# A change to a kernel

A Trainium2 kernel in raw Bass. Each change is traced through the code before it is run; then its result is given, and at the end why.

## The inputs

From the reference program:

~~~python
kernel_name = 'mk_decoder_postln_d2_seqx_r4_49c775'
~~~

The reference program's inputs, by name, type and shape:

~~~text
x: float32 [16, 128, 256]
ctx_1024: float32 [16, 128, 256]
L0_attn_w1_w: float32 [256, 256]
L0_attn_w1_b: float32 [256]
L0_attn_v1_w: float32 [256, 256]
L0_attn_v1_b: float32 [256]
L0_attn_w2_w: float32 [256, 256]
L0_attn_w2_b: float32 [256]
L0_attn_conv_w: float32 [256, 1, 3]
L0_attn_A: float32 [256, 16]
L0_attn_B_ssm: float32 [256, 16]
L0_attn_C_ssm: float32 [256, 16]
L0_attn_D_ssm: float32 [256]
L0_xattn_Wq: float32 [256, 256]
L0_xattn_Wk: float32 [256, 256]
L0_xattn_Wv: float32 [256, 256]
L0_xattn_Wo: float32 [256, 256]
L0_xattn_bo: float32 [256]
L0_ffn_Wr: float32 [256, 16]
L0_ffn_br: float32 [16]
L0_ffn_W1: float32 [16, 256, 1024]
L0_ffn_b1: float32 [16, 1024]
L0_ffn_W2: float32 [16, 1024, 256]
L0_ffn_b2: float32 [16, 256]
L1_attn_ln1_g: float32 [256]
L1_attn_ln1_b: float32 [256]
L1_attn_Wk: float32 [256, 256]
L1_attn_Wv: float32 [256, 256]
L1_attn_Wr: float32 [256, 256]
L1_attn_Wo: float32 [256, 256]
L1_attn_time_decay: float32 [256]
L1_attn_time_first: float32 [256]
L1_attn_mix_k: float32 [256]
L1_attn_mix_v: float32 [256]
L1_attn_mix_r: float32 [256]
L1_attn_ln2_g: float32 [256]
L1_attn_ln2_b: float32 [256]
L1_attn_Wfk: float32 [256, 1024]
L1_attn_Wfv: float32 [1024, 256]
L1_attn_Wfr: float32 [256, 256]
L1_xattn_gamma_x: float32 [256]
L1_xattn_beta_x: float32 [256]
L1_xattn_gamma_l: float32 [256]
L1_xattn_beta_l: float32 [256]
L1_xattn_Wq: float32 [256, 512]
L1_xattn_Wkv: float32 [256, 1024]
L1_xattn_Wo: float32 [512, 256]
L1_ffn_gate_weight: float32 [32, 256]
L1_ffn_gate_bias: float32 [32]
L1_ffn_w_gate: float32 [32, 256, 128]
L1_ffn_w_up: float32 [32, 256, 128]
L1_ffn_w_down: float32 [32, 128, 256]
L1_ffn_shared_w_gate: float32 [256, 128]
L1_ffn_shared_w_up: float32 [256, 128]
L1_ffn_shared_w_down: float32 [128, 256]
L1_ffn_anchor_w_gate: float32 [16, 256, 64]
L1_ffn_anchor_w_up: float32 [16, 256, 64]
L1_ffn_anchor_w_down: float32 [16, 64, 256]
~~~

## The kernel

This version passes the check below. Parts that the changes do not touch are left out, as marked.

~~~python
from collections import deque
from contextlib import ExitStack, contextmanager
import numpy as np
import concourse.bass as bass
from concourse import mybir
ALU = mybir.AluOpType
ACT = mybir.ActivationFunctionType
AX = mybir.AxisListType
F32 = mybir.dt.float32
F16 = mybir.dt.float16
I32 = mybir.dt.int32
U32 = mybir.dt.uint32
NBT = 16
UNITS = ((0, 4), (4, 4), (8, 3), (11, 2), (13, 2), (15, 1))
ROOMS = (0, 0, 0, 1, 0, 2)
D = 256
EPS = 1e-5
NT0 = 47
NT1 = 127
NTA = 32
LIKELY0 = 41
LIKELY1 = 114
ROW0 = 2048 + 2048 + 8
ROW1 = 256 + 256 + 256
ROWX = 258
YS = 128 * (NT1 + NTA)
ROWA = 128 + 128 + 256
PIECES = ((("w1", 256), ("v1", 256), ("w2", 256)),
# ... lines 29 to 32 left out
WCOLS = {}
WIDTH = []
# ... lines 35 to 40 left out
VEC = ["w1_b", "v1_b", "cw0", "cw1", "cw2", "Dss", "g1", "b1", "td", "tf", "mk", "mv", "mr", "g2", "b2",
       "gx", "bx", "gl", "bl"]
CST = {}
# ... lines 44 to 48 left out
NC = _at
ROWS = ["w2_b", "bo", "br", "gb"]
class Engine:
    def __init__(self, sem, chained):
        self.q, self.sem, self.n, self.seen, self.chained = [], sem, 0, {}, chained
    def wait(self, *handles):
        for sem, value in handles:
            if self.seen.get(id(sem), 0) < value:
                self.seen[id(sem)] = value
                self.q.append((sem, value))
    def __call__(self, fn, *a, w=(), sig=True, free=False, **kw):
        self.wait(*w)
        if self.chained and self.n and not free:
            self.wait((self.sem, self.n))
        if sig:
            self.n += 1
            self.q.append((fn, a, kw, self.sem, 1))
        else:
            self.q.append((fn, a, kw, None, 0))
        return (self.sem, self.n)
    def dma(self, fn, out, in_, lane, w=(), **kw):
        self.wait(*w)
        if lane.n:
            self.wait((lane.sem, lane.n))
        lane.n += 16
        self.q.append((fn, (out, in_), kw, lane.sem, 16))
        return (lane.sem, lane.n)
    def gather(self, fn, out, src, idx, lane, w=()):
        self.wait(*w)
        if lane.n:
            self.wait((lane.sem, lane.n))
        lane.n += 16
        self.q.append((fn, (out, None, src, bass.IndirectOffsetOnAxis(ap=idx, axis=0)), {}, lane.sem, 16))
        return (lane.sem, lane.n)
    def scatter(self, fn, dst, idx, src, lane, w=()):
        self.wait(*w)
        if lane.n:
            self.wait((lane.sem, lane.n))
        lane.n += 16
        self.q.append((fn, (dst, bass.IndirectOffsetOnAxis(ap=idx, axis=0), src, None), {}, lane.sem, 16))
        return (lane.sem, lane.n)
    def dma_at(self, index, most, size, out, src, lane, w=()):
        self.wait(*w)
        if lane.n:
            self.wait((lane.sem, lane.n))
        lane.n += 16
        def run(eng):
            at = eng.value_load(index, min_val=0, max_val=most)
            eng.dma_start(out, src[bass.ds(at * size, size), :]).then_inc(lane.sem, 16)
        self.q.append((run,))
        return (lane.sem, lane.n)
    def copy_at(self, index, most, size, out, src, w=()):
        self.wait(*w)
        self.n += 1
        def run(eng):
            at = eng.value_load(index, min_val=0, max_val=most)
            eng.tensor_copy(out, src[:, bass.ds(at * size, size)]).then_inc(self.sem, 1)
        self.q.append((run,))
        return (self.sem, self.n)
    def emit(self, eng, q=None):
        for item in self.q if q is None else q:
            if len(item) == 1:
                item[0](eng)
            elif len(item) == 2:
                eng.wait_ge(item[0], item[1])
            elif len(item) == 6:
                count, least, most, body, had, gets = item
                at = eng.value_load(count, min_val=0, max_val=most)
# ... lines 117 to 129 left out
    def __init__(self, sem):
        self.sem, self.n = sem, 0
class Slots:
    def __init__(self, items):
        self.q = deque((i, ()) for i in items)
    def get(self):
        return self.q.popleft()
    def put(self, item, *handles):
        self.q.append((item, handles))
def pipeline(items, every=1):
    live, items, n = [], deque(items), 0
    while items or live:
        if items and n % every == 0:
            live.append(items.popleft())
        live = [g for g in live if next(g, "end") != "end"]
        n += 1
def build(nc, ins, out):
    with ExitStack() as ctx:
        nsem = [0]
        def sem():
            nsem[0] += 1
            return ctx.enter_context(nc.semaphore(f"s{nsem[0]}"))
        T = Engine(sem(), False)
        V = Engine(sem(), True)
        A = Engine(sem(), False)
        G = Engine(sem(), True)
        S = Engine(sem(), False)
        v, a, p, t, s = nc.vector, nc.scalar, nc.gpsimd, nc.tensor, nc.sync
        arena = ctx.enter_context(nc.sbuf_tensor("arena", [128, 53200], F32))
        top, limit = [0], [53200]
        banks = [ctx.enter_context(nc.psum_tensor(f"bank{i}", [128, 512], F32)) for i in range(8)]
        def alloc(n):
            at = top[0]
            top[0] += (n + 15) // 16 * 16
            assert top[0] <= limit[0], top[0]
            return arena[:, at:at + n]
        def view(ap, off, dims, p0=0, p1=128):
            base = ap[p0:p1, off:off + 1]
            return bass.AP(tensor=base.tensor, offset=base.offset, ap=[list(base.ap[0])] + [list(d) for d in dims])
        def barrier():
            marks = [(e.sem, e.n) for e in (T, V, A, G)]
            for e in (T, V, A, G, S):
                e.wait(*marks)
        def mm(o, l, r, start, stop, w=(), sig=False):
            return T(t.matmul, o, l, r, start=start, stop=stop, w=w, sig=sig, skip_group_check=True)
        def tr(o, i, idn, w=(), sig=False):
            return T(t.transpose, o, i, idn, w=w, sig=sig)
        @contextmanager
        def where_more(count, least, most, h):
            engines = (T, V, A, G, S)
            outer = []
            for e in engines:
                e.wait(h)
                outer.append((e.q, e.n, dict(e.seen)))
                e.q = []
            yield
            for e, (q, n, seen) in zip(engines, outer):
                q.append((count, least, most, e.q, n, e.n - n))
                e.q, e.seen = q, seen
        def sbc(e, n):
            return e[:, n:n + 1]
        X = alloc(16 * D)
        XT = alloc(2 * 2048)
        vec = alloc(2 * len(VEC))
        cst = alloc(NC)
        rows = alloc(D * len(ROWS))
        abc = alloc(96)
        wo2_at = top[0]
# ... lines 198 to 209 left out
        def wcol(name, kc, c0=0, n=None):
            i, at, width = WCOLS[name]
            n = width if n is None else n
            return W[i][:, kc * WIDTH[i] + at + c0:kc * WIDTH[i] + at + c0 + n]
        def vcol(name, kc):
            i = 2 * VEC.index(name) + kc
            return vec[:, i:i + 1]
        def cc(name, i=0, n=None):
            at, width = CST[name]
            return cst[:, at + i:at + i + (width - i if n is None else n)]
        def row(name, dims, n=0):
            return view(rows, D * ROWS.index(name) + n, dims)
# ... lines 222 to 224 left out
        def load_w(i):
            return S.dma(s.dma_start, view(W[i], 0, [[WIDTH[i], 2], [1, WIDTH[i]]]), ins[f"w{i}"].rearrange("(k p) n -> p k n", p=128), Lane(sem()))
        h_abc = S.dma(s.dma_start, abc[:, 0:96], ins["abc"], Lane(sem()))
        h_vec = S.dma(s.dma_start, vec[:, 0:2 * len(VEC)], ins["vec"], Lane(sem()))
        h_cst = S.dma(s.dma_start, cst, ins["cst"], Lane(sem()))
        h_x, h_w = [], [None] * 5
# ... lines 231 to 238 left out
        def bank(i):
            return banks[i][:, :]
# ... lines 241 to 272 left out
        def scaled(src, r, dst, nb, w):
            A.wait(*w)
            for b in range(nb):
                h = A(a.activation, dst(b), src(b), ACT.Copy, scale=r[:, b:b + 1])
            return h
        def to_feature(src, w, nb=4, nk=2):
            got = []
            for kc in range(nk):
                bk, bw = ps.get()
                T.wait(*w, *bw)
                for b in range(nb):
                    h = tr(bank(bk)[:, b * 128:(b + 1) * 128], src(b, kc), ident, sig=(b == nb - 1))
                got.append((kc, bk, h))
            return got
        top[0] = marks[0]
        P = alloc(4096)
        tmpA = alloc(32)
        K = alloc(2 * 256)
# ... lines 291 to 296 left out
        kd = nc.dram_tensor("kd", [256, 256], F32, kind="Internal").ap()
# ... lines 298 to 322 left out
        def load_toeplitz(q):
            tb, tw = mP.get()
            got = []
            for m in range(2):
                src = bass.AP(tensor=kd.tensor, offset=(128 * m + 16 * q) * 256 + 64, ap=[[1, 64], [256, 16], [1, 128]])
                got.append(S.dma(s.dma_start, view(tb, 0, [[128, 16], [1, 128]], 64 * m, 64 * m + 64), src, lanes[(2 * q + m) % 10], w=[h_kd, *tw]))
            return tb, got
# ... lines 330 to 461 left out
        OH = held[:, 736:992].bitcast(F16)
        xd0 = nc.dram_tensor("xd0", [2048, 256], F32, kind="Internal").ap()
# ... lines 464 to 466 left out
        V(v.memset, none, 0.0, free=True)
        xs1 = nc.dram_tensor("xs1", [(32 * 17 + 1) * 128, ROWX], F32, kind="Internal").ap()
        xsa = nc.dram_tensor("xsa", [(16 * 17 + 1) * 128, ROWX], F32, kind="Internal").ap()
        ys1 = nc.dram_tensor("ys1", [YS + 7 * 2048, 256], F32, kind="Internal").ap()
        fills = deque([(xsa, 2176 * e, 2176) for e in range(16)] + [(xs1, 2176 * e, 2176) for e in range(32)] + [(xsa, 16 * 2176, 128), (xs1, 32 * 2176, 128)])
        ys0 = nc.dram_tensor("ys0", [NT0 * 128, 256], F32, kind="Internal").ap()
# ... lines 473 to 475 left out
        def fill_zeros(src, width, w):
            if fills:
                dst, at, n = fills.popleft()
                k = n // 128 * ROWX // width
                to = bass.AP(tensor=dst.tensor, offset=at * ROWX, ap=[[k * width, 128], [width, k], [1, width]])
                h_fill.append(S.dma(s.dma_start, to, view(src, 0, [[0, k], [1, width]]), fl[len(h_fill) % 3], w=[w]))
        ctxb = Slots([alloc(1024) for _ in range(2)])
        cT = Slots([alloc(1024) for _ in range(2)])
# ... lines 484 to 492 left out
        cnd = nc.dram_tensor("cnd", [2048, 256], F32, kind="Internal").ap()
# ... lines 494 to 506 left out
        def softmax_block(bk, h, nh, nk, m, mo):
            V(v.tensor_reduce, m[:, mo:mo + nh], view(bank(bk), 0, [[nk, nh], [1, nk]]), AX.X, ALU.max, w=[h], free=True)
            b1, bw = sb.get()
            h = V(v.tensor_tensor, view(b1, 0, [[nk, nh], [1, nk]]), view(bank(bk), 0, [[nk, nh], [1, nk]]), view(m, mo, [[1, nh], [0, nk]]), ALU.subtract, w=bw)
            ps.put(bk, h)
            yield
            h = A(a.activation, b1, b1, ACT.Exp, w=[h])
            return b1, h
        def turn_block(b1, h):
            bk, bw = ps.get()
            T.wait(h, *bw)
            for j in range(4):
                h = tr(bank(bk)[:, j * 128:(j + 1) * 128], b1[:, j * 128:(j + 1) * 128], ident, sig=(j == 3))
            sb.put(b1, h)
            b2, bw = pt.get()
            h = A(a.activation, b2, bank(bk), ACT.Copy, w=[h, *bw])
            ps.put(bk, h)
            return b2, h
        C = [dict() for _ in range(4)]
        def xrow(g):
            return lambda b: X[:, (4 * g + b) * 256:(4 * g + b) * 256 + 256]
        def load_c(g):
            cb, cw = ctxb.get()
            C[g]["ctx"] = cb, S.dma(s.dma_start, view(cb, 0, [[256, 4], [1, 256]]), cv[g], clane[g % 2], w=cw)
# ... lines 531 to 579 left out
        def norm_c(g):
            cb, hc = C[g]["ctx"]
            nb, w = cnb.get()
            V.wait(hc)
            h = yield from layernorm(lambda b: cb[:, b * 256:(b + 1) * 256], lambda b: nb[:, b * 256:(b + 1) * 256], 4, w=w, act=True)
            ctxb.put(cb, h, C[g]["turned"])
            if g + 2 < 4:
                load_c(g + 2)
            yield
            h_cn.append(S.dma(s.dma_start, cnd[512 * g:512 * g + 512, :].rearrange("(b t) f -> t b f", b=4), view(nb, 0, [[256, 4], [1, 256]]), nlane, w=[h]))
            cnb.put(nb, h_cn[-1])
            yield
        def parts(g, b):
            q, k = C[g]["q"], C[g]["k"]
            keys = [[k[32 * r:32 * r + 32, m * 512 + b * 128:m * 512 + b * 128 + 128] for r in range(4)] for m in range(2)]
            ques = [[q[32 * r:32 * r + 32, j * 512 + b * 128:j * 512 + b * 128 + 128] for r in range(4)] for j in range(4)]
            return keys, ques
        def four():
            got = [ps.get() for _ in range(4)]
            for _, bw in got:
                T.wait(*bw)
            return [i for i, _ in got]
# ... lines 602 to 616 left out
        def turned_max(m, hm):
            bk, bw = ps.get()
            h = tr(bank(bk)[:, 0:128], m, ident, w=[hm, *bw], sig=True)
            mq.put(m, h)
            mt, w = mT.get()
            hm = A(a.activation, mt, bank(bk)[:, 0:128], ACT.Copy, w=[h, *w])
            ps.put(bk, hm)
            return mt, hm
# ... lines 625 to 670 left out
        def logits(c0, nb, name, E, hx):
            for kc, bk, h in to_feature(lambda b, kc: X[:, (c0 + b) * 256 + kc * 128:(c0 + b) * 256 + kc * 128 + 128], [hx], nb):
                h = A(a.activation, XT[:, kc * 2048 + c0 * 128:kc * 2048 + (c0 + nb) * 128], bank(bk)[:, 0:128 * nb], ACT.Copy, w=[h])
                ps.put(bk, h)
            yield
            bk, bw = ps.get()
            T.wait(h, *bw)
            for b in range(nb):
                c = c0 + b
                for kc in range(2):
                    h = mm(bank(bk)[:, b * E:b * E + E], XT[:, kc * 2048 + c * 128:kc * 2048 + c * 128 + 128], wcol(name, kc), kc == 0, kc == 1, sig=(b == nb - 1 and kc == 1))
            return bk, h
# ... lines 683 to 726 left out
        def nothing():
            yield
        for g in range(2):
            load_c(g)
        for _ in pre_c(0):
            pass
        pre, post, es, slot = None, None, None, [0]
        def fill():
            if post:
                next(post, None)
            if pre and slot[0] % 3 != 2:
                next(pre, None)
            if slot[0] % 3 == 2:
                next(norm, None)
            slot[0] += 1
# ... lines 742 to 763 left out
        for _ in post:
            pass
        for _ in post_c(3):
# ... lines 767 to 832 left out
            def products(c, b, lo, hi, h, h0):
                T.wait(h, h0)
                for kk in range(KK):
                    h = mm(bank(bk)[:, 0:NT], view(lo, kk, [[KK, 128]]), view(hi, kk, [[KK, NT]]), c == 0 and kk == 0, c == 15 and kk == KK - 1, sig=True)
                bufs.put(b, h)
                return h
# ... lines 839 to 854 left out
        GT = XT[:, 0:2048]
# ... lines 856 to 858 left out
        for _ in route(16, 2, NT0, OH, h, alloc, alloc, r["big"], r):
# ... lines 860 to 866 left out
                h = tr(bank(bk)[0:16, b * 128:(b + 1) * 128], Gm[:, (4 * g + b) * 16:(4 * g + b) * 16 + 16], ident, sig=(b == 3))
            h_gt = V(v.tensor_copy, GT[0:16, g * 512:(g + 1) * 512], bank(bk)[0:16, :], w=[h], free=True)
            ps.put(bk, h_gt)
        wring = Slots([alloc(ROW0) for _ in range(5)])
        xring = Slots([alloc(256) for _ in range(5)])
        xtr = Slots([alloc(256) for _ in range(2)])
        hr = Slots([XT[:, 2048:3072], XT[:, 3072:4096], alloc(1024)])
        yr = Slots([alloc(256) for _ in range(3)])
        wl = [Lane(sem()) for _ in range(8)]
        xl = [Lane(sem()) for _ in range(8)]
        yl = [Lane(sem()) for _ in range(3)]
        G.wait(r["h"], *h_xd)
        S.wait(r["hexp"])
        exps, gidx = r["exp"].bitcast(I32), r["gidx"].bitcast(I32)
        wbank = ins["bank0"]
        h_ys, first = [], []
        def tile0(i):
            wt, ww = wring.get()
            hw = S.dma_at(exps[0:1, i:i + 1], 15, 128, wt, wbank, wl[i % 5], w=[*ww, *first[i - 1:i]])
            xt_, xw = xring.get()
            hx = G.gather(p.indirect_dma_start, xt_, xd0, gidx[:, i:i + 1], xl[i % 5], w=xw)
            if i < 4:
                first.append(hx)
            yield
            yield
            bk, bw = ps.get()
            T.wait(hx, *bw)
            for j in range(2):
                h = tr(bank(bk)[:, j * 128:(j + 1) * 128], xt_[:, j * 128:(j + 1) * 128], ident, sig=(j == 1))
            xring.put(xt_, h)
            xt2, xw = xtr.get()
            h = V(v.tensor_copy, xt2, bank(bk)[:, 0:256], w=[h, *xw], free=True)
            ps.put(bk, h)
            yield
            T.wait(h, hw)
            hb, hbw = hr.get()
            for mg in range(2):
                bk, bw = ps.get()
                T.wait(*bw)
                hs = []
                for m in range(4):
                    mm_ = 4 * mg + m
                    for j in range(2):
                        h = mm(bank(bk)[:, m * 128:(m + 1) * 128], wt[:, 1024 * j + 128 * mm_:1024 * j + 128 * mm_ + 128], xt2[:, j * 128:(j + 1) * 128], j == 0, j == 1, sig=(m == 3 and j == 1))
                for m in range(4):
                    mm_ = 4 * mg + m
                    o_, i_ = hb[:, mm_ * 128:(mm_ + 1) * 128], bank(bk)[:, m * 128:(m + 1) * 128]
                    if mg:
                        hh = V(v.tensor_scalar, o_, i_, sbc(wt, 4096 + mm_), 0.0, ALU.add, ALU.max, w=[h, *hbw], free=True)
                    else:
                        hh = A(a.activation, o_, i_, ACT.Relu, bias=sbc(wt, 4096 + mm_), w=[h, *hbw])
                if mg:
                    h1 = hh
                else:
                    h0 = hh
                ps.put(bk, hh)
            xtr.put(xt2, h)
            yield
            yield
            bk, bw = ps.get()
            T.wait(h0, h1, *bw)
            for m in range(8):
                h = mm(bank(bk)[:, 0:256], hb[:, m * 128:(m + 1) * 128], wt[:, 2048 + m * 256:2048 + m * 256 + 256], m == 0, m == 7, sig=(m == 7))
            wring.put(wt, h)
            hr.put(hb, h)
            yb, yw = yr.get()
            h = A(a.activation, yb, bank(bk)[:, 0:256], ACT.Copy, w=[h, *yw])
            ps.put(bk, h)
            h = S.dma(s.dma_start, ys0[i * 128:(i + 1) * 128, :], yb, yl[i % 3], w=[h])
            yr.put(yb, h)
            h_ys.append(h)
            yield
        kvd = nc.dram_tensor("kvd", [2048, 1024], F32, kind="Internal").ap()
        cbuf = Slots([arena[:, 48848 + 512 * i:49360 + 512 * i] for i in range(2)])
        cnT = Slots([arena[:, 49872 + 512 * i:50384 + 512 * i] for i in range(2)])
        kvo, rope = Slots([]), Slots([])
        cnl, kvl = [Lane(sem()) for _ in range(2)], [Lane(sem()) for _ in range(2)]
        h_kv, loaded, turning = [], [], []
        def load_cn():
            u = len(loaded)
            if u < 8:
                cb, w = cbuf.get()
                loaded.append((cb, A.dma(a.dma_start, view(cb, 0, [[256, 2], [1, 256]]), cnd[256 * u:256 * u + 256, :].rearrange("(b t) f -> t b f", b=2), cnl[u % 2], w=[*h_cn, *w])))
        def context(u):
            cb, hc = loaded[u]
            ct, cw = cnT.get()
            for kc, bk, h in to_feature(lambda b, kc: cb[:, b * 256 + kc * 128:b * 256 + kc * 128 + 128], [hc], 2):
                hl = A(a.activation, ct[:, kc * 256:kc * 256 + 256], bank(bk)[:, 0:256], ACT.Identity, scale=vcol("gx", kc), bias=vcol("bx", kc), w=[h, *cw])
                ps.put(bk, hl)
            cbuf.put(cb, h)
            load_cn()
            yield
            for b in range(2):
                ob, ow = kvo.get()
                bk, bw = ps.get()
                T.wait(hl, h_w[3], *h_late, *bw)
                for kc in range(2):
                    h = mm(bank(bk), ct[:, kc * 256 + b * 128:kc * 256 + b * 128 + 128], wcol("kv2", kc, 0, 512), kc == 0, kc == 1, sig=(kc == 1))
                rb, rw = rope.get()
                V(v.tensor_tensor, view(rb, 0, [[64, 8], [1, 64]]), view(bank(bk), 0, [[64, 8], [1, 64]]), view(cc("cos"), 0, [[0, 8], [1, 64]]), ALU.mult, w=[h, *rw, *ow], free=True)
                h = V(v.tensor_tensor, view(ob, 0, [[64, 8], [32, 2], [1, 32]]), view(bank(bk), 32, [[64, 8], [-32, 2], [1, 32]]), view(cc("sin"), 0, [[0, 8], [32, 2], [1, 32]]), ALU.mult, free=True)
                ps.put(bk, h)
                hr_ = G(p.tensor_tensor, rb, rb, ob[:, 0:512], ALU.add, w=[h])
                bk, bw = ps.get()
                T.wait(*bw)
                for kc in range(2):
                    h = mm(bank(bk), ct[:, kc * 256 + b * 128:kc * 256 + b * 128 + 128], wcol("kv2", kc, 512, 512), kc == 0, kc == 1, sig=(kc == 1))
                hv = A(a.activation, ob[:, 512:1024], bank(bk), ACT.Copy, w=[h, *ow])
                ps.put(bk, hv)
                if b:
                    cnT.put(ct, h)
                turning.append((2 * u + b, ob, rb, hr_))
                yield
                turn_keys()
            yield
        def turn_keys():
            n, ob, rb, hr_ = turning.pop(0)
            bk, bw = ps.get()
            T.wait(hr_, *bw)
            for m in range(4):
                h = tr(bank(bk)[:, m * 128:(m + 1) * 128], rb[:, m * 128:(m + 1) * 128], ident, sig=(m == 3))
            rope.put(rb, h)
            hk = A(a.activation, ob[:, 0:512], bank(bk), ACT.Copy, w=[h, hr_])
            ps.put(bk, hk)
            h_kv.append(A.dma(a.dma_start, kvd[128 * n:128 * n + 128, :], ob, kvl[n % 2], w=[hk]))
            kvo.put(ob, h_kv[-1])
        ticks, units = [0], []
        def tick():
            if ticks[0] % 2 == 0 and ticks[0] < 16:
                units.append(context(ticks[0] // 2))
            ticks[0] += 1
            units[:] = [c for c in units if next(c, "end") != "end"]
        def fetch():
            yield
            load_cn()
            load_cn()
        pipeline([tile0(i) for i in range(LIKELY0 - 4)] + [fetch()] + [tile0(i) for i in range(LIKELY0 - 4, LIKELY0)])
        with where_more(counts[0:1, 0:1], LIKELY0, NT0, r["hn"]):
            kept = wl
            wl, xl, yl = ([Lane(sem()) for _ in range(n)] for n in (5, 5, 3))
            S.wait(h_tail)
            pipeline([tile0(i) for i in range(LIKELY0, NT0)])
            V.wait(*h_ys[LIKELY0:])
            V(v.memset, r["exp"][:, 0:1], 0.0)
        wl = kept
        del h_ys[LIKELY0:]
        tick()
        for e in (T, V, A, G):
            e.wait(*h_ys[-3:])
        G.wait(h_tail, *h_ys)
        barrier()
        cl = [Lane(sem()) for _ in range(8)]
        posi = posi0.bitcast(I32)
        def comb0(u):
            got = {}
            for b in range(2):
                c = 2 * u + b
                for kk in range(2):
                    buf, w = yg.get()
                    got[b, kk] = (buf, G.gather(p.indirect_dma_start, buf, ys0, posi[:, 2 * c + kk:2 * c + kk + 1], cl[4 * (u % 2) + 2 * b + kk], w=w))
            yield
            bk, bw = ps.get()
            T.wait(h_gt, *bw, *h_late)
            for b in range(2):
                c = 2 * u + b
                h = mm(bank(bk)[:, b * 256:(b + 1) * 256], GT[0:16, c * 128:(c + 1) * 128], b2r[0:16, :], True, True, sig=(b == 1))
            xx = X[:, u * 512:u * 512 + 512]
            h = V(v.tensor_tensor, xx, bank(bk), xx, ALU.add, w=[h, *h_xd], free=True)
            ps.put(bk, h)
            hx = [h, h]
            for kk in range(2):
                for b in range(2):
                    c = 2 * u + b
                    buf, hb = got[b, kk]
                    hx[b] = V(v.scalar_tensor_tensor, X[:, c * 256:c * 256 + 256], buf, sbc(mx, 8 * c + kk), X[:, c * 256:c * 256 + 256], ALU.mult, ALU.add, w=[hb, hx[b]], free=True)
                    yg.put(buf, hx[b])
            yield
            rows2 = lambda b: X[:, (2 * u + b) * 256:(2 * u + b) * 256 + 256]
            return (yield from layernorm(rows2, rows2, 2, act=True, again=once[:, 2 * u:2 * u + 2]))
        top[0] = marks[2]
        dec = alloc(512)
        sm2 = alloc(32)
        xnb = Slots([alloc(512) for _ in range(4)])
        XN = Slots([alloc(516) for _ in range(5)])
        db = Slots([alloc(512) for _ in range(2)])
        mix = Slots([alloc(512) for _ in range(8)])
        ek, ekv, sa, sbb = (Slots([alloc(512) for _ in range(2)]) for _ in range(4))
        er = Slots([alloc(512) for _ in range(2)])
        wk = Slots([alloc(512) for _ in range(3)])
        XI = Slots([alloc(512) for _ in range(3)])
        kk_ = Slots([alloc(2048) for _ in range(2)])
        rl = Slots([alloc(512) for _ in range(3)])
        th = Slots([alloc(512) for _ in range(2)])
        for i in range(2):
            kvo.put(XT[:, 2048 + 1024 * i:3072 + 1024 * i])
            rope.put(alloc(512))
        none = alloc(ROWX)
        assert top[0] <= 48848
        V(v.memset, none, 0.0, free=True)
        tdc = [vec[:, 2 * VEC.index("td"):2 * VEC.index("td") + 2]]
        h = A(a.activation, sm2[:, 0:2], tdc[0], ACT.Exp)
        h = A(a.activation, sm2[:, 2:4], sm2[:, 0:2], ACT.Exp, scale=-1.0, w=[h])
        V.wait(h)
        V(v.memset, dec, 0.0)
        for m in range(2):
            V(v.tensor_scalar, view(dec, 256 * m + 1, [[128, 2], [1, 127]]), view(cc("ones"), 0, [[0, 2], [1, 127]]), sbc(sm2, 2 + m), None, ALU.mult)
        for _ in range(5):
            b, _w = XN.get()
            h = G(p.memset, b, 0.0)
            XN.put(b, h)
        def affine(src, hs, gn, bn):
            xn, xw = XN.get()
            for kc, bk, h in to_feature(src, [hs], 2):
                hn = V(v.tensor_scalar, view(xn, 258 * kc + 1, [[129, 2], [1, 128]]), view(bank(bk), 0, [[128, 2], [1, 128]]), vcol(gn, kc), vcol(bn, kc), ALU.mult, ALU.add, w=[h, *xw], free=True)
                ps.put(bk, hn)
            return xn, hn, h
        now = [[258, 2], [129, 2], [1, 128]]
        def phase_e(u):
            xg = lambda b: X[:, (2 * u + b) * 256:(2 * u + b) * 256 + 256]
            xx = X[:, u * 512:u * 512 + 512]
            hx, hr2 = yield from comb0(u)
            xb, xw = xnb.get()
            h = scaled(xg, once[:, 2 * u:2 * u + 2], lambda b: xb[:, b * 256:(b + 1) * 256], 2, [hx, hr2, *xw])
            fill_zeros(none, ROWX, (V.sem, V.n))
            yield
            xn, hn, h = affine(lambda b, kc: xb[:, b * 256 + kc * 128:b * 256 + kc * 128 + 128], h, "g1", "b1")
            xnb.put(xb, h)
            mixed = []
            dbuf, dw = db.get()
            hd = G(p.tensor_tensor, view(dbuf, 0, [[256, 2], [128, 2], [1, 128]]), view(xn, 1, now), view(xn, 0, now), ALU.subtract, w=[hn, *dw])
            V.wait(hd)
            for name in ("mk", "mv", "mr"):
                b, w = mix.get()
                V.wait(*w)
                for kc in range(2):
                    h = V(v.scalar_tensor_tensor, view(b, 256 * kc, [[128, 2], [1, 128]]), view(dbuf, 256 * kc, [[128, 2], [1, 128]]), vcol(name, kc), view(xn, 258 * kc, [[129, 2], [1, 128]]), ALU.mult, ALU.add, free=kc > 0 or name != "mk")
                mixed.append((b, h))
            XN.put(xn, h)
            db.put(dbuf, h)
            fill_zeros(none, ROWX, (V.sem, V.n))
            yield
            T.wait(h_w[2], *h_late)
            wkb, ww = wk.get()
            bks = []
            for (b, h), name in zip(mixed, ("k1", "v1r", "r1")):
                bk, bw = ps.get()
                T.wait(h, *bw)
                for m in range(2):
                    for kc in range(2):
                        h = mm(bank(bk)[:, 256 * m:256 * m + 256], wcol(name, kc, m * 128, 128), b[:, kc * 256:kc * 256 + 256], kc == 0, kc == 1, sig=(m == 1 and kc == 1))
                bks.append((bk, h))
                mix.put(b, h)
            e, w = ek.get()
            he = A(a.activation, e, bank(bks[0][0]), ACT.Exp, w=[bks[0][1], *w])
            for m in range(2):
                he = A(a.activation, view(e, 256 * m, [[128, 2]]), view(bank(bks[0][0]), 256 * m, [[128, 2]]), ACT.Exp, bias=vcol("tf", m), w=[he])
            ps.put(bks[0][0], he)
            r_, w = er.get()
            hr_ = A(a.activation, r_, bank(bks[2][0]), ACT.Exp, scale=-1.0, w=[bks[2][1], *w])
            ps.put(bks[2][0], hr_)
            s2, w2 = sbb.get()
            h = V(v.tensor_tensor_scan, s2, dec, e, 0.0, ALU.mult, ALU.add, w=[he, *w2], free=True)
            V(v.tensor_scalar, s2, s2, 1e-8, None, ALU.add)
            h2 = V(v.scalar_tensor_tensor, s2, r_, 1.0, s2, ALU.add, ALU.mult, w=[hr_])
            ev, w = ekv.get()
            h = V(v.tensor_tensor, ev, bank(bks[1][0]), e, ALU.mult, w=[he, bks[1][1], *w], free=True)
            ps.put(bks[1][0], h)
            ek.put(e, h)
            V(v.reciprocal, s2, s2)
            s1, w1 = sa.get()
            h = V(v.tensor_tensor_scan, s1, dec, ev, 0.0, ALU.mult, ALU.add, w=w1)
            ekv.put(ev, h)
            hw_ = V(v.tensor_tensor, wkb, s1, s2, ALU.mult, w=ww)
            er.put(r_, hw_)
            sa.put(s1, hw_)
            sbb.put(s2, hw_)
            fill_zeros(none, ROWX, (T.sem, T.n))
            yield
            T.wait(hw_)
            xi, w = XI.get()
            bk, bw = ps.get()
            T.wait(*bw)
            for b in range(2):
                for kc in range(2):
                    h = mm(bank(bk)[:, b * 256:(b + 1) * 256], wkb[:, kc * 256 + b * 128:kc * 256 + b * 128 + 128], wcol("o1", kc), kc == 0, kc == 1, sig=(b == 1 and kc == 1))
            hi_ = V(v.tensor_tensor, xi, bank(bk), xx, ALU.add, w=[h, hx, *w])
            ps.put(bk, hi_)
            wk.put(wkb, h)
            xb, xw = xnb.get()
            h = yield from layernorm(lambda b: xi[:, b * 256:(b + 1) * 256], lambda b: xb[:, b * 256:(b + 1) * 256], 2, w=xw, act=True)
            hxx = G(p.tensor_tensor, xx, xx, xi, ALU.add, w=[hi_])
            XI.put(xi, hxx, h)
            yield
            xn, hn, h = affine(lambda b, kc: xb[:, b * 256 + kc * 128:b * 256 + kc * 128 + 128], h, "g2", "b2")
            xnb.put(xb, h)
            hh, w = mix.get()
            hs_ = G(p.tensor_tensor, view(hh, 0, [[256, 2], [128, 2], [1, 128]]), view(xn, 1, now), view(xn, 0, now), ALU.add, w=[hn, *w])
            fill_zeros(none, ROWX, (V.sem, V.n))
            yield
            kb, kw = kk_.get()
            t_, tw = th.get()
            bk, bw = ps.get()
            T.wait(hn, *bw)
            for b in range(2):
                for kc in range(2):
                    h = mm(bank(bk)[:, b * 256:(b + 1) * 256], view(xn, 258 * kc + 129 * b + 1, [[1, 128]]), wcol("fr", kc), kc == 0, kc == 1, sig=(b == 1 and kc == 1))
            h2 = A(a.activation, t_, bank(bk), ACT.Tanh, scale=0.5, w=[h, *tw])
            ps.put(bk, h2)
            XN.put(xn, h, hs_)
            T.wait(hs_)
            for m2 in range(4):
                bk, bw = ps.get()
                T.wait(*bw)
                for m in range(2):
                    for kc in range(2):
                        h = mm(bank(bk)[:, 256 * m:256 * m + 256], wcol("fk", kc, (2 * m2 + m) * 128, 128), hh[:, kc * 256:kc * 256 + 256], kc == 0, kc == 1, sig=(m == 1 and kc == 1))
                rb, rw = rl.get()
                hr_ = A(a.activation, rb, bank(bk), ACT.Relu, scale=0.5, w=[h, *rw])
                ps.put(bk, hr_)
                hkk = G(p.tensor_tensor, kb[:, m2 * 512:m2 * 512 + 512], rb, rb, ALU.mult, w=[hr_, *kw])
                rl.put(rb, hkk)
            mix.put(hh, h)
            yield
            T.wait(hkk)
            bk, bw = ps.get()
            T.wait(*bw)
            for b in range(2):
                for m in range(8):
                    h = mm(bank(bk)[:, b * 256:(b + 1) * 256], kb[:, m * 256 + b * 128:m * 256 + b * 128 + 128], wfv[:, m * 256:m * 256 + 256], m == 0, m == 7, sig=(b == 1 and m == 7))
            h3 = V(v.scalar_tensor_tensor, t_, t_, 1.0, bank(bk), ALU.add, ALU.mult, w=[h, h2])
            ps.put(bk, h3)
            h3 = V(v.scalar_tensor_tensor, xx, t_, 0.5, xx, ALU.mult, ALU.add, w=[hxx])
            th.put(t_, h3)
            kk_.put(kb, h)
            yield
            yield from layernorm(xg, xg, 2, act=True, again=once[:, 2 * u:2 * u + 2])
            yield
        live, todo, n = [], deque(phase_e(u) for u in range(8)), 0
        while todo or live:
            for _ in range(2 if n < 5 else 1):
                tick()
            if todo:
                live.append(todo.popleft())
            live = [e for e in live if next(e, "end") != "end"]
            n += 1
        assert len(h_kv) == 16
        barrier()
        limit[0] = 53200
        top[0], limit[0] = 45216, 53200
        XB = Slots([alloc(6 * ROWX) for _ in range(2)])
        wd = alloc(224)
        h_wd = S.dma(s.dma_start, wd, ins["wd"], Lane(sem()))
        def chooser(nb):
            got = [alloc(n * nb) for n in (32, 32, 32, 4, 16, 16, 4, 8, 8, 6)] + [alloc(96 * nb).bitcast(F16), alloc(8 * nb).bitcast(F16)]
            return got + [alloc(192 * nb), alloc(32), alloc(nb), alloc(32 * nb), alloc(16 * nb), alloc(7 * nb)]
        rooms = [chooser(4), chooser(2), chooser(1)]
        tri16, ones16 = alloc(64).bitcast(F16), alloc(64).bitcast(F16)
        run = alloc(48)
        run1, runa = run[:, 0:32], run[:, 32:48]
        pki = alloc(4 * 28)
        spare = alloc(ROWA)
        V(v.tensor_copy, tri16, cc("tri"))
        V(v.tensor_copy, ones16, cc("ones"), free=True)
        V(v.tensor_scalar, run1, cc("iota", 0, 32), 2176.0, None, ALU.mult, free=True)
        V(v.tensor_scalar, runa, cc("iota", 0, 16), 2176.0, None, ALU.mult, free=True)
        sl = [Lane(sem()) for _ in range(7)]
        h_s1, h_sa = [], []
        top[0], limit[0] = marks[3], 45216
        xnb = Slots([alloc(1024) for _ in range(2)])
        LT = Slots([alloc(1024) for _ in range(2)])
        qT = Slots([alloc(2048) for _ in range(2)])
        kl = Slots([alloc(2048) for _ in range(2)])
        KV = Slots([alloc(1536) for _ in range(5)])
        sb = Slots([alloc(512) for _ in range(8)])
        pt = Slots([alloc(512) for _ in range(4)])
        sm = Slots([alloc(32) for _ in range(5)])
        oT2 = Slots([alloc(512) for _ in range(2)])
        clane2 = [Lane(sem()) for _ in range(5)]
        F = [dict() for _ in range(4)]
        FB = [dict() for _ in range(16)]
        def pre_f(g):
            c = F[g]
            xg = xrow(g)
            xb, xw = xnb.get()
            h = scaled(xg, once[:, 4 * g:4 * g + 4], lambda b: xb[:, b * 256:(b + 1) * 256], 4, xw)
            yield
            lt, lw = LT.get()
            c["lt"] = lt
            for kc, bk, h in to_feature(lambda b, kc: xb[:, b * 256 + kc * 128:b * 256 + kc * 128 + 128], [h]):
                hl = A(a.activation, lt[:, kc * 512:kc * 512 + 512], bank(bk), ACT.Identity, scale=vcol("gl", kc), bias=vcol("bl", kc), w=[h, *lw])
                ps.put(bk, hl)
            xnb.put(xb, h)
            yield
            T.wait(hl, h_w[3], *h_late)
            q, qw = qT.get()
            kt, kw = kl.get()
            c["q"], c["kl"], c["hl"] = q, kt, hl
            for m in range(4):
                bk, bw = ps.get()
                T.wait(*bw)
                for kc in range(2):
                    h = mm(bank(bk), wcol("q2", kc, m * 128, 128), lt[:, kc * 512:kc * 512 + 512], kc == 0, kc == 1, sig=(kc == 1))
                c["hq"] = A(a.activation, q[:, m * 512:(m + 1) * 512], bank(bk), ACT.Copy, scale=0.125, w=[h, *qw])
                ps.put(bk, c["hq"])
                yield
                bk, bw = ps.get()
                T.wait(*bw)
                for kc in range(2):
                    h = mm(bank(bk), wcol("kv2", kc, m * 128, 128), lt[:, kc * 512:kc * 512 + 512], kc == 0, kc == 1, sig=(kc == 1))
                c["hk"] = V(v.tensor_copy, kt[:, m * 512:(m + 1) * 512], bank(bk), w=[h, *kw], free=True)
                ps.put(bk, c["hk"])
                yield
        def load_kv():
            n = len(got_kv)
            if n < 16:
                kv, w = KV.get()
                got_kv.append((kv, S.dma(s.dma_start, kv[:, 0:1024], kvd[128 * n:128 * n + 128, :], clane2[n % 5], w=[*h_kv, *w])))
        got_kv = []
        def keys_f(g, b):
            c = FB[4 * g + b]
            lt = F[g]["lt"]
            load_kv()
            c["kv"], c["hkx"] = got_kv[4 * g + b]
            yield
            bk, bw = ps.get()
            T.wait(F[g]["hl"], *bw)
            for kc in range(2):
                h = mm(bank(bk), lt[:, kc * 512 + b * 128:kc * 512 + b * 128 + 128], wcol("kv2", kc, 512, 512), kc == 0, kc == 1, sig=(kc == 1))
            c["hv"] = A(a.activation, c["kv"][:, 1024:1536], bank(bk), ACT.Copy, w=[h, c["hkx"]])
            ps.put(bk, c["hv"])
            if b == 3:
                LT.put(lt, h)
            yield
        def half_f(g, b, hf):
            c, f = FB[4 * g + b], F[g]
            q, keys = f["q"], ((c["kv"], 128, 0), (f["kl"], 512, b * 128))
            m_, mw = sm.get()
            got = [ps.get() for _ in range(2)]
            T.wait(f["hq"], f["hk"], c["hkx"], *got[0][1], *got[1][1])
            hs = [None, None]
            for j in range(2):
                ch = 2 * hf + j
                for src, (k, step, at) in enumerate(keys):
                    for rg in range(2):
                        r64 = slice(64 * rg, 64 * rg + 64)
                        hs[rg] = mm(bank(got[rg][0])[:, j * 256 + src * 128:j * 256 + src * 128 + 128], q[r64, ch * 512 + b * 128:ch * 512 + b * 128 + 128],
                                    k[r64, ch * step + at:ch * step + at + 128], True, True, sig=(j == 1 and src == 1))
            if hf:
                if b == 3:
                    qT.put(q, *hs)
                    kl.put(f["kl"], *hs)
            es = []
            for rg in range(2):
                bk = got[rg][0]
                hm = V(v.tensor_reduce, m_[:, 2 * rg:2 * rg + 2], view(bank(bk), 0, [[256, 2], [1, 256]]), AX.X, ALU.max, negate=True, w=[hs[rg], *mw], free=True)
                e, ew = sb.get()
                for j in range(2):
                    h = A(a.activation, e[:, j * 256:(j + 1) * 256], bank(bk)[:, j * 256:(j + 1) * 256], ACT.Exp, bias=sbc(m_, 2 * rg + j), accum_out=sbc(m_, 4 + 2 * rg + j), w=[hm, *ew])
                ps.put(bk, h)
                es.append((e, h))
# ... lines 1327 to 1367 left out
        def choose_f(u, c0, nb, hx):
# ... lines 1369 to 1441 left out
            placing.append(place(c0, nb, hx, hp, placed[u]))
            if u < len(UNITS) - 1:
                yield from placing[-1]
        placing = []
# ... lines 1446 to 1450 left out
            def anchor_rows():
                b, w = XB.get()
                A(a.activation, view(b, 0, [[ROWX, nb], [1, 256]]), view(xg, 0, [[256, nb], [1, 256]]), ACT.Copy, w=[hx, *w])
                return b, A(a.activation, view(b, 256, [[ROWX, nb], [1, 2]]), view(wd, 14 * c0 + 12, [[14, nb], [1, 2]]), ACT.Copy, w=[h_wd])
            def rows_of(c):
                b, w = XB.get()
                A(a.activation, view(b, 0, [[ROWX, 6], [1, 256]]), view(xg, 256 * c, [[0, 6], [1, 256]]), ACT.Copy, w=[hx, *w])
                return b, A(a.activation, view(b, 256, [[ROWX, 6], [1, 2]]), view(wd, 14 * (c0 + c), [[2, 6], [1, 2]]), ACT.Copy, w=[ht])
# ... lines 1459 to 1511 left out
        for _ in range(2):
# ... lines 1513 to 1524 left out
        WB = arena[:, marks[4]:marks[4] + 32 * ROW1]
        h_wb, r1 = [], {}
        def load_experts():
            i = len(h_wb)
            h_wb.append(S.dma(s.dma_start, view(WB, 4 * i * ROW1, [[ROW1, 4], [1, ROW1]]), ins["bank1"][512 * i:512 * (i + 1), :].rearrange("(e p) n -> p e n", p=128), Lane(sem()), w=[r1["h"]] if i >= 4 else ()))
        def early():
            yield
            S.wait((T.sem, T.n), (V.sem, V.n), (A.sem, A.n), (G.sem, G.n))
            for i in range(4):
                load_experts()
        pipeline(items + [post_f(*done[0])] + [nothing() for _ in range(2)] + [early(), post_f(*done[1])] + [nothing() for _ in range(5)] + [shared(g) for g in range(4)])
        for _ in placing[-1]:
# ... lines 1537 to 1583 left out
        def scale_row(n, xt_, hx):
            tw = twd[:, 2 * n:2 * n + 2]
            V(v.tensor_copy, tw[:, 0:1], xt_[:, 256:257], w=[hx], free=True)
            return tw, V(v.scalar_tensor_tensor, tw.bitcast(I32)[:, 1:2], cc("part"), 128.0 * n, xt_[:, 257:258], ALU.add, ALU.max, free=True)
        def send(n, tw, yb, h, hd):
            h = G.scatter(p.indirect_dma_start, ys1, tw.bitcast(I32)[:, 1:2], yb, yl1[n % 4], w=[h, hd])
            yr.put(yb, h)
            h_y.append(h)
        def anchors(i):
# ... lines 1593 to 1600 left out
            for n in two:
                wt, ww = aring.get()
                E = S if n % 4 == 3 else A
                ws.append((wt, E.dma_at(exps[0:1, n:n + 1], 15, 128, wt[:, 0:ROWA], ins["banka"], wl[n % 8], w=[ra["h"], *ww])))
            if i % 2 and len(h_wb) < 8:
                load_experts()
            yield
# ... lines 1608 to 1692 left out
        for _ in tables(16, NTA, runa, ra):
# ... lines 1694 to 1696 left out
        pipeline(items + [anchors(i) for i in range(NTA // 2)])
        assert len(h_sh) == 4 and len(h_wb) == 8
        S.wait(*h_s1)
        V.wait(r1["h"])
        wring = Slots([])
        for _ in range(2):
# ... lines 1703 to 1708 left out
        pipeline([tile1(i, NTA + i) for i in range(LIKELY1)])
        known = len(h_y)
        with where_more(counts[0:1, 1:2], LIKELY1, NT1, r1["hn"]):
            xl1, yl1 = [Lane(sem()) for _ in range(6)], [Lane(sem()) for _ in range(4)]
# ... lines 1713 to 1753 left out
        def _(e):
            S.emit(e)
        @block.tensor
        def _(e):
            T.emit(e)
        @block.vector
        def _(e):
            V.emit(e)
        @block.scalar
        def _(e):
            A.emit(e)
        @block.gpsimd
        def _(e):
            G.emit(e)
def constants():
    c = np.zeros((128, NC), np.float32)
    def put(name, val):
        at, w = CST[name]
        c[:, at:at + w] = val
# ... lines 1773 to 1790 left out
def destinations():
    r = np.arange(128)
    wd = np.zeros((128, 16, 7, 2), np.float32)
    wd[:, :, 6, 0] = 0.1
    wd[:, :, :, 1] = YS + 896 * np.arange(16)[None, :, None] + 7 * r[:, None, None] + np.arange(7)[None, None, :]
    return wd.reshape(128, 224)
def selectors():
    r = np.arange(128)
    lines = (r[:, None] % 32 == np.arange(4)[None, :])[:, :, None].repeat(128, 2).reshape(128, 512)
    halves = np.broadcast_to(np.arange(32)[None, :] < 16, (128, 32))
    return np.concatenate([lines, halves, ~halves], 1).astype(np.float32)
def kernel(**inputs):
    import concourse.bacc as bacc
    from concourse.bass_utils import run_bass_kernel_spmd as run
    I = {k: np.asarray(x) for k, x in inputs.items()}
# ... lines 1806 to 1819 left out
    abc = cat([I[n][128 * m:128 * m + 128] for n in ("L0_attn_A", "L0_attn_B_ssm", "L0_attn_C_ssm") for m in range(2)])
    rows = np.zeros((len(ROWS), 256), np.float32)
    for i, n in enumerate(("L0_attn_w2_b", "L0_xattn_bo", "L0_ffn_br", "L1_ffn_gate_bias")):
        rows[i, :I[n].shape[0]] = I[n]
# ... lines 1824 to 1835 left out
    ins = {k: nc.dram_tensor(f"in_{k}", x.shape, mybir.dt.from_np(x.dtype), kind="ExternalInput").ap() for k, x in arrays.items()}
    out = nc.dram_tensor("out_x", (2048, 256), F32, kind="ExternalOutput").ap()
# ... lines 1838 to 1841 left out
~~~

## The check

Each version is built for the chip and then run in the instruction-level simulator with its race detector on. The run must end, and the outputs must be finite and agree with the reference within bounds. A version can fail by a data race, a semaphore race, a deadlock, NaN or inf, wrong values, a read of memory that it has not written, or a refusal by the build. The simulator fills memory that was never written with NaN and refuses most reads of bytes that still belong to an earlier tile.

## Change 1, to the kernel above

~~~diff
--- before.py
+++ after.py
@@ -976,7 +976,10 @@
                 if b:
                     cnT.put(ct, h)
                 turning.append((2 * u + b, ob, rb, hr_))
+                if len(turning) > 1:
+                    turn_keys()
                 yield
+            if u == 7:
                 turn_keys()
             yield
         def turn_keys():
@@ -1052,14 +1055,15 @@
         mix = Slots([alloc(512) for _ in range(8)])
         ek, ekv, sa, sbb = (Slots([alloc(512) for _ in range(2)]) for _ in range(4))
         er = Slots([alloc(512) for _ in range(2)])
-        wk = Slots([alloc(512) for _ in range(3)])
-        XI = Slots([alloc(512) for _ in range(3)])
+        wk = Slots([alloc(512) for _ in range(2)])
+        XI = Slots([alloc(512) for _ in range(2)])
         kk_ = Slots([alloc(2048) for _ in range(2)])
         rl = Slots([alloc(512) for _ in range(3)])
         th = Slots([alloc(512) for _ in range(2)])
         for i in range(2):
             kvo.put(XT[:, 2048 + 1024 * i:3072 + 1024 * i])
             rope.put(alloc(512))
+        kvo.put(alloc(1024))
         none = alloc(ROWX)
         assert top[0] <= 48848
         V(v.memset, none, 0.0, free=True)
@@ -1211,6 +1215,8 @@
             n += 1
         assert len(h_kv) == 16
         barrier()
+        for e in (V, A, G, S):
+            e.wait(*h_kv[-2:])
         limit[0] = 53200
         top[0], limit[0] = 45216, 53200
         XB = Slots([alloc(6 * ROWX) for _ in range(2)])
~~~

### Trace

1. Hunks in order.
   - `context`: `turn_keys()` runs after each body only if `len(turning) > 1`, plus once at `u == 7`. It touches `turning`, `kvo`, `rope`, `ps`, `kvl` and `kvd`.
   - Allocations: `wk` and `XI` go from 3 slots of 512 to 2.
   - Allocations: `kvo` gains `alloc(1024)`.
   - After the barrier: V, A, G and S wait on `h_kv[-2:]`.

2. Schedule of contexts. `tick` starts unit u at tick 2u and steps older units first. Unit u runs its load part at 2u, body b=0 at 2u+1, body b=1 at 2u+2 and the tail at 2u+3. The bodies therefore come in order n = 0..15, one per tick. The tick before phase E runs only unit 0's load part, so nothing is taken from the still empty `kvo` and `rope`.

3. Does every key block get turned once?
   - Body 0: length 1, no turn. Body 1: length 2, turns 0. Body 2 turns 1, body 8 turns 7, body 15 turns 14.
   - Unit 7's tail then turns 15, at tick 17, the same tick as before.
   - That is 16 entries in order, so `assert len(h_kv) == 16` holds and `kvl[n % 2]` sees the same sequence.

4. Can `rope`, still 2 slots, run empty?
   - Body 0 takes r0. Body 1 takes r1, then turn 0 returns r0.
   - Body 2 takes r0 while r1 is pending, then turn 1 returns r1. Body 15 finds one slot in the same way.
   - The get precedes the turn and one slot is always there. Reuse carries T's transpose handle through `w=[h, *rw, *ow]`.

5. `kvo` over 3 slots.
   - Bodies 0, 1, 2 take x0, x1 and the new slot; body 3 takes x0 with the handle `h_kv[0]`.
   - V's first write waits on `*ow`, its second follows on the same queue with that wait already passed, and A's write of `ob[:, 512:1024]` also waits on `*ow`.
   - Both halves are written before the DMA reads them: V and then A write 0:512, and A writes 512:1024.

6. Does the delayed turn lose an order inside one block?
   - T waits for `hr_` of its own tuple before reading `rb`. The overwrite of `ob[:, 0:512]` waits on `[h, hr_]`, so G's read of it is over.
   - The DMA waits on `hk`, a later count of A.sem than that block's `hv`. The Trainium skill states that the ScalarE queue is strict FIFO, and `hk`'s count needs every earlier increment of A.sem.
   - Between them now stand the next block's A copy and V pair, which touch another `ob` and `rb`. Each wait names an instruction emitted earlier, so no cycle forms. `turn_keys` takes a bank only after the body has returned both of its own.

7. Is `wk` with 2 slots enough? It is taken in one segment of `phase_e` and put in the next, and the older unit steps first, so at most one is out. V's write waits for the matmul handle by `w=ww`.

8. Is `XI` with 2 slots enough?
   - It is held across `layernorm`, whose yields are left out (call them k). The older unit puts before the younger gets, so k slots are out at once.
   - `xnb` has 4 slots of 512 in unchanged code. The first use holds one for one segment; the second is held over k yields plus one more, so k+1. In the steady state k+2 ≤ 4, hence k ≤ 2.
   - That span covers about k+4 units of the 8 in flight, so the bound is really exercised. Two `XI` slots suffice.
   - The new write of `xi` is a chained V instruction and waits on `hxx` and the layernorm handle through `*w`. G's read is covered by `hxx`; A's read rests on the returned handle, inside unseen code.

9. Space: minus 512 twice, plus 1024, all multiples of 16, so `none` stands at the same offset and `assert top[0] <= 48848` sees the same total. The new slot lies in memory that the barrier before `comb0` and the waits on `h_ys[-3:]` have cleared of engine accesses and `ys0` stores.

10. The new slot against the next phase.
   - `barrier()` marks only T, V, A and G semaphores, which do not count DMA completion. The old `kvo` slots lie in `XT`, but the third lies in the arena that is allocated again.
   - Is the added wait complete? `h_kv[-2:]` is n = 14 on `kvl[0]` at 128 and n = 15 on `kvl[1]` at 128. Each lane waits for its previous DMA before the next, so these values cover all 16.
   - The Trainium skill states that only the full increment of 16 means landed data, and both values are full.
   - V, A, G and S are the queues that write SBUF. T is missing, but it writes PSUM only. S matters for `h_wd`, and it waits. Closed.

11. Values: `kvd[128 * n...]` receives the same contents for every n, and `load_kv` still waits on `*h_kv`.

12. Weighing: no fault stands. The riskiest new access is the store from the third `kvo` slot still reading while the next phase overwrites it; `e.wait(*h_kv[-2:])` closes it. The remaining doubt is the unseen `layernorm`, bounded by `xnb`. The forecast is a pass.

Verdict before the run: it passes the check (chance of passing: 93 in 100).

### Result

The version passed the check. It also gave the right result on a Trainium2 chip.

## Why change 1 passed

A near version failed with a data race:

~~~text
RaceCondition: Single-core race (core 0)
WRITE(arena) without proper synchronization with prior op READ(arena) that updates s67 to 128, but this WRITE only waited on s67 >= 112. Both are SDMA packets (numbered per (queue, engine) ring, over the whole run, in the order their producers registered them): prior is packets on HWDGE queue of Activation (qActDynamicHW) engines 0,1,2,3,4,5,6,7,8,9,10,11,12,13,14,15 (#22 on engine 0); current is packets on HWDGE queue of SP (qSPDynamicHW) engines 0,1,2,3,4,5,6,7,8,9,10,11,12,13,14,15 (#180 on engine 0): different DMA queues, and nothing but a waited semaphore orders packets across queues. Rem [cut]
[cut]
~~~

From that version to this one:

~~~diff
--- before.py
+++ after.py
@@ -1216,4 +1216,6 @@
         assert len(h_kv) == 16
         barrier()
+        for e in (V, A, G, S):
+            e.wait(*h_kv[-2:])
         limit[0] = 53200
         top[0], limit[0] = 45216, 53200
~~~

The riskiest point is the end of the third `kvo` slot's life. The two older slots lie in `XT`; `kvo.put(alloc(1024))` puts the third in arena space that is allocated again after `barrier()`. That barrier collects only the semaphores of T, V, A and G, and the stores to `kvd` count on the `kvl` lanes instead.

By the code, blocks take the slots in turn, so block 14 (14 mod 3 = 2) uses the third one. Its store is the eighth on `kvl[0]`, so it completes at 8 × 16 = 128.

The near version lacks only the added wait. Its message shows that shape: an Activation-queue READ of `arena` that brings s67 to 128, and an SP-queue WRITE that had waited only for 112. The READ is thus likely block 14's store. The WRITE is likely the load of `wd`, as `load_kv` waits on `*h_kv`; the message names neither.

`e.wait(*h_kv[-2:])` on V, A, G and S asks for 128 on both lanes. Each lane's DMA waits for the one before it, so two handles cover all 16 stores.

The deciding rule is in the message, that only a waited semaphore orders packets across queues, and in the DMA skill page, that only the full increment means completion. The pass and the chip run agree; the chip without the wait is not run.

The trace in hindsight. Step 10 decided it: it saw that `barrier()` omits DMA completion, that the third slot lies in reused arena, and that the added wait asks for 128 on both lanes. The near version's message confirms the last value. Recounted: 16 turns, the last at tick 17; 512 + 512 released against 1024 added. Step 8 rests partly on the unseen `layernorm` and on a bound drawn from `xnb`: with k yields, k + 2 ≤ 4 gives k ≤ 2. The pass settles that two `XI` slots suffice at build and that its reuse raised no race in the simulator. Step 10 did not name the block in the third slot; it is block 14, one of the two handles waited for.

To carry over. When a change adds a staging slot in memory that a later phase allocates again, check that the engines writing there, and DMAs from another queue, are ordered by a waited semaphore after the last DMA reading it, because a barrier over engine semaphores does not by itself cover DMA lanes.
